# A change to a kernel

A Trainium2 kernel in raw Bass. Each change is traced through the code before it is run; then its result is given, and at the end why.

## The inputs

From the reference program:

~~~python
kernel_name = 'mk_flamingo_gated_d2_seqx_r4_a7a548'
~~~

The reference program's inputs, by name, type and shape:

~~~text
x: float32 [16, 256, 256]
ctx_1024: float32 [16, 256, 256]
g_xattn: float32 [2]
g_ffn: float32 [2]
L0_xattn_igate_w: float32 [8, 768]
L0_xattn_igate_b: float32 [8]
L0_xattn_fgate_w: float32 [8, 768]
L0_xattn_fgate_b: float32 [8]
L0_xattn_ln_scale: float32 [256]
L0_ffn_W_fc: float32 [1024, 256]
L0_ffn_b_fc: float32 [1024]
L0_ffn_A_fc: float32 [16, 256]
L0_ffn_B_fc: float32 [1024, 16]
L0_ffn_W_proj: float32 [256, 1024]
L0_ffn_b_proj: float32 [256]
L0_ffn_A_proj: float32 [16, 1024]
L0_ffn_B_proj: float32 [256, 16]
L1_xattn_Wq: float32 [256, 256]
L1_xattn_Wkv: float32 [256, 512]
L1_xattn_Wc: float32 [256, 256]
L1_ffn_router_w: float32 [256, 8]
L1_ffn_router_b: float32 [8]
L1_ffn_w1: float32 [8, 256, 512]
L1_ffn_b1: float32 [8, 512]
L1_ffn_w2: float32 [8, 512, 256]
L1_ffn_b2: float32 [8, 256]
L1_ffn_sw1: float32 [2, 256, 512]
L1_ffn_sb1: float32 [2, 512]
L1_ffn_sw2: float32 [2, 512, 256]
L1_ffn_sb2: float32 [2, 256]
~~~

## The kernel

This version passes the check below. Parts that the changes do not touch are left out, as marked.

~~~python
from contextlib import ExitStack
import numpy as np
import concourse.bass as bass
from concourse import mybir
from concourse.alu_op_type import AluOpType as ALU
F32 = mybir.dt.float32
F32R = mybir.dt.float32r
BF16 = mybir.dt.bfloat16
ACT = mybir.ActivationFunctionType
AX = mybir.AxisListType
RMAX = bass.bass_isa.ReduceOp.max
P = 128
# ... lines 13 to 21 left out
def after(engine, semaphore, value):
    if not isinstance(value, int) or value > 0:
        engine.wait_ge(semaphore, value)
def alone(engine, semaphore, value, passed):
    if not isinstance(value, int) or value > 0:
        engine.wait_ge(semaphore, value)
        engine.sem_inc(passed, 1)
def cleared_semaphores(nc, ctx, prefix):
# ... lines 30 to 32 left out
    def semaphore(name):
# ... lines 34 to 36 left out
class Chain:
    def __init__(self, engine, semaphore, per, passed=None):
        self.engine, self.semaphore, self.per, self.passed = engine, semaphore, per, passed
    def begin(self, n):
        self.base, self.step = n * self.per, 0
    def __call__(self, instruction):
        self.step += 1
        assert self.step <= self.per
        instruction.then_inc(self.semaphore, 1)
        if self.passed is None:
# ... lines 47 to 66 stand in the diff
    J = S // P
    LO = 32
    HALF = P // 2
class FirstInputs:
    def __init__(self, nc, ctx, sem, ctx_in, ctx_t, ln_scale, ln_s, m_dram):
        S, D, H, J = Mlstm.S, Mlstm.D, Mlstm.H, Mlstm.J
# ... lines 73 to 118 left out
        def sb(name, shape, dt=F32R):
            return ctx.enter_context(nc.sbuf_tensor("b_" + name, shape, dt))
        self.R, self.D, self.FF = rank, 256, w_fc_t.shape[2]
        self.KD, self.KF = self.D // P, self.FF // P
        self.G = 2 * rank
        self.WIDE = self.D + self.G
# ... lines 125 to 184 left out
    LAST = 2
    def __init__(self, nc, ctx, sem, tok_all, ident, m_dram):
        B, S, H, J = Mlstm.B, Mlstm.S, Mlstm.H, Mlstm.J
        def sb(name, shape):
            return ctx.enter_context(nc.sbuf_tensor("ar_" + name, shape, F32))
# ... lines 190 to 207 left out
        H, S, LO = Mlstm.H, Mlstm.S, Mlstm.LO
        for at, dst, placed in ((0, self.f, f_placed), (LO, self.gate_i, i_placed)):
# ... lines 210 to 234 left out
        step = Chain(dve, self.scan, 2)
# ... lines 236 to 239 left out
        step(dve.scalar_tensor_tensor(out=log_f, in0=f, scalar=0.0, in1=small, op0=ALU.min, op1=ALU.subtract))
# ... lines 241 to 255 left out
        rows, done = ((self.a, self.a_done), (self.thr, self.thr_done))[i]
# ... lines 257 to 272 left out
    B, S, H, J = Mlstm.B, Mlstm.S, Mlstm.H, Mlstm.J
# ... lines 274 to 277 left out
        sem = cleared_semaphores(nc, ctx, "a_")
        first = FirstInputs(nc, ctx, sem, ctx_in, ctx_t, ln_scale, lora.ln_s, m_dram)
        rows = GateRows(nc, ctx, sem, tok_all, ident, m_dram)
# ... lines 281 to 285 left out
    B, S, D, H, J, LO, HALF = Mlstm.B, Mlstm.S, Mlstm.D, Mlstm.H, Mlstm.J, Mlstm.LO, Mlstm.HALF
    T = 2 * J
    TOK = T * P
# ... lines 289 to 292 left out
        def sb(name, shape, dt=F32):
            return ctx.enter_context(nc.sbuf_tensor("ag_" + name, shape, dt))
        def bank(name, shape):
            return ctx.enter_context(nc.psum_tensor("ag_" + name, shape, F32))
        sem = cleared_semaphores(nc, ctx, "ag_")
# ... lines 298 to 321 left out
        padded, up_padded, down_hi_done, down_lo_done = sem("padded"), sem("up_padded"), sem("down_hi_done"), sem("down_lo_done")
# ... lines 323 to 565 left out
    B, S, D, H, DH, J = Mlstm.B, Mlstm.S, Mlstm.D, Mlstm.H, Mlstm.DH, Mlstm.J
# ... lines 567 to 580 left out
        def sb(name, shape, dt=F32):
            return ctx.enter_context(nc.sbuf_tensor("a_" + name, shape, dt))
# ... lines 583 to 617 left out
        b_zt_done, b_zt_hi_done, b_zt_lo_done = [sem(f"b_{k}") for k in ("zt_done", "zt_hi_done", "zt_lo_done")]
# ... lines 619 to 893 left out
    J, S, D, H = 2, 256, 256, 16
# ... lines 895 to 900 left out
        def sb(name, shape, dt=F32):
            return ctx.enter_context(nc.sbuf_tensor("c_" + name, shape, dt, side="right"))
        J, S, D = self.J, self.S, self.D
        self.ctx_t, self.parts = t["ctx_t"], (t["wq"], t["wk"], t["wv"], t["wc"])
# ... lines 905 to 925 left out
    D, FF, G, WIDE = lora.D, lora.FF, lora.G, lora.WIDE
    T = 4
    TOK = T * P
    CHUNKS = x_all.shape[1] // T
    KD, KF = D // P, FF // P
# ... lines 931 to 933 left out
    LAST = T - 1
    HT = lora.late_hn.shape[1]
    with ExitStack() as ctx:
        def sb(name, shape, dt=F32):
            return ctx.enter_context(nc.sbuf_tensor("b_" + name, shape, dt))
        def bank(name, shape):
            return ctx.enter_context(nc.psum_tensor("b_" + name, shape, F32))
        sem = cleared_semaphores(nc, ctx, "b_")
# ... lines 942 to 958 left out
        z_done, zt_done, zt_hi_done, zt_lo_done = sem("z_done"), sem("zt_done"), sem("zt_hi_done"), sem("zt_lo_done")
        low_done, low_hi_done, low_lo_done = sem("low_done"), sem("low_hi_done"), sem("low_lo_done")
        padded, sums_done, low2_kept = sem("padded"), sem("sums_done"), sem("low2_kept")
# ... lines 962 to 964 left out
        gelu_hi = sem("gelu_hi")
# ... lines 966 to 978 left out
        S = attn.S
# ... lines 980 to 1184 left out
            def before_last(n):
                split_zt(n + 1, range(0, 1))
                dve.wait_ge(x_added, 3 * T)
                for j in range(AT):
                    dve.bn_stats(a_stats[:, j, :], x_all[:, j, :]).then_inc(a_stats_done, 1)
                split_zt(n + 1, range(1, KD))
                for j in range(AT):
                    dve.wait_ge(a_stats_done, j + 1)
                    dve.bn_aggr(a_mv[:, j, :], a_stats[:, j, :]).then_inc(a_mv_done, 1)
                split_low(n + 1)
                low_weight(0, 1)
                keep_low2(n)
                low_weight(1, 0)
                first_norm(range(attn.J))
                gelus(n + 1)
# ... lines 1200 to 1365 left out
            outputs_last(CHUNKS - 1)
class RoutedRows:
# ... lines 1368 to 1378 stand in the diff
        self.banks = [ctx.enter_context(nc.psum_tensor(f"d_bank{i}", [P, 512], F32)) for i in range(self.EARLY)]
        self.zt_hi, self.zt_lo = [[self.tokens(u, part) for u in range(2)] for part in range(2)]
    def tokens(self, u, part):
        return self.e_hi[u][:].rearrange("p (k c t) -> p k c t", k=2, c=self.KD)[:, part]
def phase_attention(nc, x_all, ident, half_neg, attn, routed):
    B, S, D, H = 16, 256, 256, 16
# ... lines 1385 to 1387 left out
    PAIRS = H // 2
    K_MAX = K3 + 2
    OSLOT = 32
    QUAD = P // OSLOT
    QUADS = H // QUAD
    R = 3
# ... lines 1394 to 1399 left out
    with ExitStack() as ctx:
        def sb(name, shape, dt=F32):
            return ctx.enter_context(nc.sbuf_tensor("c_" + name, shape, dt))
        sem = cleared_semaphores(nc, ctx, "c_")
# ... lines 1404 to 1440 left out
        z_done, zt_done, zt_hi_done, zt_lo_done = sem("z_done"), sem("zt_done"), sem("zt_hi_done"), sem("zt_lo_done")
# ... lines 1442 to 1457 left out
        d_stats, d_mv, d_rstd = sb("d_stats", [P, routed.TILES, 6]), sb("d_mv", [P, routed.TILES, 2]), sb("d_rstd", [P, routed.TILES])
# ... lines 1459 to 1463 left out
            def load(n):
                after(sync, ct_lo_done, n - 1)
                sync.dma_start(c_raw[n % CR][:], ctx_t[:, :, n * S:(n + 1) * S]).then_inc(c_loaded[n % CR], 16)
# ... lines 1467 to 1621 left out
        def _(dve):
# ... lines 1623 to 1672 left out
            def routed_stats(some):
# ... lines 1674 to 1676 left out
                for t in some:
                    dve.wait_ge(d_stats_done, t + 1)
                    dve.bn_aggr(d_mv[:, t, :], d_stats[:, t, :]).then_inc(d_mv_done, 1)
# ... lines 1680 to 1686 stand in the diff
                dve.tensor_tensor(routed.zt_lo[r], d_zt_ps[r], routed.zt_hi[r], ALU.subtract).then_inc(d_zt_lo_done, 1)
# ... lines 1688 to 1939 left out
def moe_sizes(x_all, router_w, w2_in):
    class S:
        D, E, NE, FF = 256, router_w.shape[2], w2_in.shape[0], w2_in.shape[2] * P
        TILES = x_all.shape[1]
        T = 2
        TOK = T * P
        CHUNKS = TILES // T
        KD, KF = D // P, FF // P
# ... lines 1948 to 1960 stand in the diff
            return ctx.enter_context(nc.sbuf_tensor("d_" + name, shape, dt))
# ... lines 1962 to 1973 stand in the diff
            w2_hi, w2_lo = sb("w2_hi", [P, S.E, S.KF, S.D], F32R), sb("w2_lo", [P, S.E, S.KF, S.D], F32R)
            s1_hi, s1_lo = routed.w1_hi, routed.w1_lo
# ... lines 1976 to 1978 left out
            banks = routed.banks + [ctx.enter_context(nc.psum_tensor(f"d_bank{i}", [P, 512], F32)) for i in range(routed.EARLY, 8)]
            z_in_loaded = [sem(f"z_in_loaded{u}") for u in range(2)]
            e_loaded = [sem(f"e_loaded{u}") for u in range(2)]
        route = moe_route(nc, S, M, ctx, sem, x_all, tanh_g, ident, half_neg, routed, w1_in, router_b, b1_in, w2_in, z_rows, zt_kept)
        experts = moe_experts(nc, S, M, ctx, sem, route, ident, passed, w1_in, w2_in, b2_in, z_rows, y_rows, zt_kept)
        combine = moe_combine(nc, S, M, sem, route, experts, x_all, tanh_g, zt_kept, y_rows, out)
        block = ctx.enter_context(nc.Block())
        @block.sync
        def _(sync):
            route.sync(sync)
            experts.sync(sync)
            combine.sync(sync)
        @block.gpsimd
# ... lines 1992 to 1998 stand in the diff
            experts.scalar(act)
            combine.scalar(act)
# ... lines 2001 to 2010 left out
def moe_route(nc, S, M, ctx, sem_of, x_all, tanh_g, ident, half_neg, routed, w1_in, router_b, b1_in, w2_in, z_rows, zt_kept):
    E, NE, KD, KF, FF, D, T, TOK, TOP = S.E, S.NE, S.KD, S.KF, S.FF, S.D, S.T, S.TOK, S.TOP
    TILES, CHUNKS = S.TILES, S.CHUNKS
    HR, GR = 3, 4
# ... lines 2015 to 2018 left out
    PT = 2 * T
    GT = 4 * T
# ... lines 2021 to 2025 left out
    def sb(name, shape, dt=F32):
        return ctx.enter_context(nc.sbuf_tensor("dr_" + name, shape, dt))
    def sem(name):
# ... lines 2029 to 2035 stand in the diff
            return routed.tokens(u, part)
        return M.w2_hi[:, TURNED_AT[u], KD * part:KD * part + KD, :]
    def turned_all(engine, u):
        engine.wait_ge(zt_stored[u], 32 * ((CHUNKS - 1 - u) // ZR + 1))
        engine.wait_ge(gates_done, CHUNKS)
# ... lines 2041 to 2050 left out
    mean_var, rstd = [sb(f"mean_var{u}", [P, PT, 2]) for u in range(NR)], [sb(f"rstd{u}", [P, PT]) for u in range(NR)]
    gates, top = sb("gates", [P, GT, E]), sb("top", [P, GT, 8])
    top_i, top_f = sb("top_i", [P, GT, 8], mybir.dt.uint32), sb("top_f", [P, GT, TOP])
# ... lines 2054 to 2073 stand in the diff
        return M.banks[(n * KF + m) % HR] if isinstance(n, int) and n < MID else M.banks[m]
    def y_bank(n, u):
        return M.banks[7 if isinstance(n, int) and n < MID else 6 + u][:].rearrange("p (t d) -> p t d", t=T)
# ... lines 2077 to 2080 left out
    z_done, zt_done, zt_hi_done, zt_lo_done = sem("z_done"), sem("zt_done"), sem("zt_hi_done"), sem("zt_lo_done")
    gates_done, both_done, rank_done, pos_done, pos_kept = sem("gates_done"), sem("both_done"), sem("rank_done"), sem("pos_done"), sem("pos_kept")
    route, ranked = sem("route"), sem("ranked")
    hid_done, gelu_hi, gelu_full, gelu_lo = sem("hid_done"), sem("gelu_hi"), sem("gelu_full"), sem("gelu_lo")
    y_done, x_added = sem("y_done"), sem("x_added")
    scattered = [sem(f"scattered{i}") for i in range(2)]
# ... lines 2087 to 2093 stand in the diff
    ALL_SPLITS = list(SPLITS.values()) + [2, 3]
    def on_sync(sync):
        for dst, src in ((b1[:], b1_in), (rb[:], router_b.partition_broadcast(P))):
            sync.dma_start(dst, src).then_inc(small_loaded, 16)
        sync.dma_start(w2_raw, w2_in[E]).then_inc(shared_loaded, 16)
# ... lines 2099 to 2107 left out
        def load(n):
            sync.wait_ge(zt_stored[n % ZR], 32 * (n // ZR + 1))
            if n >= DIRECT + 2:
# ... lines 2111 to 2117 stand in the diff
                sync.dma_start(z_rows[bass.ds(row, TOK), :].rearrange("(t p) d -> p t d", p=P), zeros[:]).then_inc(padded, 16)
        for r in range(2):
# ... lines 2120 to 2136 left out
        at = [sync.value_load(M.tiles_at[:, 1, u:u + 1], min_val=0, max_val=(E + 1) * S.ROWS - TOK) for u in range(2)]
# ... lines 2138 to 2140 left out
        for u in range(2):
            sync.dma_start(M.z_in[u][:], z_rows[bass.ds(at[u], TOK), :].rearrange("(t p) d -> p t d", p=P)).then_inc(M.z_in_loaded[u], 16)
        for u in range(ZR):
            sync.wait_ge(zt_stored[u], 32 * ((CHUNKS - 1 - u) // ZR + 1))
    def on_gpsimd(pool):
        def rstds(q):
            pool.wait_ge(mv_done, PT * (q + 1))
            pool.tensor_scalar(rstd[q % NR][:], mean_var[q % NR][:, :, 1], LN_EPS, None, ALU.add).then_inc(var_eps, 1)
            pool.wait_ge(var_eps, q + 1)
            pool.tensor_tensor(rstd[q % NR][:], rstd[q % NR][:], half_neg[:, 0:PT], ALU.pow).then_inc(rstd_done, 1)
        def scatter(i):
# ... lines 2152 to 2167 stand in the diff
        pool.iota(expert[:], pattern=[[1, E]], base=0, channel_multiplier=0, allow_small_or_imprecise_dtypes=True)
        pool.iota(M.count[:], pattern=[[S.ROWS, E]], base=0, channel_multiplier=0, allow_small_or_imprecise_dtypes=True)
        pool.iota(base[:], pattern=[[S.ROWS, E + 1]], base=0, channel_multiplier=0, allow_small_or_imprecise_dtypes=True)
        pool.iota(tile_no[:], pattern=[[1, S.PAIR_TILES]], base=0, channel_multiplier=0, allow_small_or_imprecise_dtypes=True)
        pool.wait_ge(pool_ready, 1)
        pool.affine_select(out=above[:, 0, :], in_=above[:, 0, :], compare_op=ALU.is_gt, fill=0.0, base=0,
                           pattern=[[1, P]], channel_multiplier=-1).then_inc(pool_ready, 1)
        rstds(2)
        for h in range(CHUNKS):
            if h == 2:
                scatter(0)
            if PT * (h + 3) < TILES:
                rstds(h + 3)
            if h >= 2 and PT * (h - 2) < TILES:
                for i in range(max(1, PT * (h - 2)), PT * (h - 1)):
                    scatter(i)
    def on_scalar(act, turn_experts):
# ... lines 2185 to 2234 left out
    def on_vector(dve, turn_experts):
# ... lines 2236 to 2253 left out
        def hidden(n, m):
            dve.wait_ge(gelu_hi, n * KF + m + 1)
            dve.wait_ge(gelu_full, n * KF + m + 1)
            dve.tensor_tensor(g_lo[n % 2][:, m, :], g_full[:, m % GR, :], g_hi[n % 2][:, m, :], ALU.subtract).then_inc(gelu_lo, 1)
        def output(n):
# ... lines 2259 to 2265 stand in the diff
            step(dve.tensor_tensor(gates[:], gates_ps[g % 2][:, :, 1, :],
                                   rb[:].rearrange("p (a e) -> p a e", a=1).broadcast_to([P, GT, E]), ALU.add))
            step(dve.tensor_tensor(gates[:], gates_ps[g % 2][:, :, 0, :], gates[:], ALU.add))
            for t in range(GT):
                ins = dve.max(top[:, t, :], gates[:, t, :])
            step(ins)
            for t in range(GT):
                ins = dve.max_index(top_i[:, t, :], top[:, t, :], gates[:, t, :])
# ... lines 2274 to 2279 stand in the diff
                                   top_f[:].rearrange("p t (k a) -> p t k a", a=1).broadcast_to([P, GT, TOP, E]), ALU.is_equal))
            after(dve, rank_done, g - 1)
            dve.tensor_tensor(both[g % 2][:, 0:GT, :], pick[:, :, 0, :], pick[:, :, 1, :], ALU.add).then_inc(both_done, 1)
# ... lines 2283 to 2292 left out
        chain = Chain(dve, last, 48)
        chain.begin(0)
        def count_tiles():
            dve.tensor_copy(pad_i[:, 0:E], M.count[0:1, :]).then_inc(pads_done, 1)
            dve.tensor_copy(pad_i[:, E:E + 1], base[0:1, E:E + 1]).then_inc(pads_done, 1)
# ... lines 2298 to 2300 left out
            chain(dve.tensor_scalar(tiles[:], tiles[:], ROUND, ROUND, ALU.add, ALU.subtract))
            chain(dve.tensor_copy(ends[:, 0:1], zero1[:, 0:1]))
# ... lines 2303 to 2330 stand in the diff
        def split_first(u):
            dve.wait_ge(first_hi, 2 * (u + 1))
# ... lines 2333 to 2337 left out
        for done in (stats_done, mv_done, z_done):
            dve.sem_inc(done, PT)
# ... lines 2340 to 2348 left out
        for h in range(CHUNKS):
# ... lines 2350 to 2378 left out
            if h == 8:
                count_tiles()
# ... lines 2381 to 2387 stand in the diff
                place_tiles(range(E // 2, E))
                write_tables()
        turn_experts(dve)
        output(CHUNKS - 1)
    def on_tensor(pe, turn_experts):
# ... lines 2393 to 2487 left out
        first = MID + 2
        loops = (CHUNKS - 1 - first) // 2
# ... lines 2490 to 2499 left out
    stage = Stage()
    stage.sync, stage.gpsimd, stage.scalar, stage.vector, stage.tensor = on_sync, on_gpsimd, on_scalar, on_vector, on_tensor
    stage.small_loaded, stage.scattered, stage.split_lo, stage.tables_done = small_loaded, scattered, split_lo, tables_done
    stage.gelu_lo, stage.y_done, stage.x_added, stage.exp_done, stage.den, stage.diff = gelu_lo, y_done, x_added, exp_done, den, diff
    return stage
def moe_experts(nc, S, M, ctx, sem_of, route, ident, passed, w1_in, w2_in, b2_in, z_rows, y_rows, zt_kept):
    E, KD, KF, FF, D, T, TOK = S.E, S.KD, S.KF, S.FF, S.D, S.T, S.TOK
    HR, AHEAD = 4, 2
    ORDER = (("load_w", 3), ("begin", 1), ("split_w", 2), ("load", 4), ("turn_in", 2), ("first", 1), ("second", 0))
    def sem(name):
        return sem_of("e_" + name)
    def one(name, shape, dt=F32):
        return ctx.enter_context(nc.sbuf_tensor(f"de_{name}", shape, dt))
    def sb(name, shape, dt=F32):
        return [one(f"{name}{u}", shape, dt) for u in range(2)]
# ... lines 2515 to 2520 stand in the diff
    first_kept = one("first_kept", [P, 2 * KD * TOK], F32R)
# ... lines 2522 to 2527 left out
    z_loaded, w_loaded = [sem(f"z_loaded{u}") for u in range(2)], [sem(f"w_loaded{u}") for u in range(2)]
    stored = [sem(f"stored{u}") for u in range(2)]
    w_hi_done, w_lo_done = sem("w_hi_done"), sem("w_lo_done")
    zt_done, zt_hi_done, zt_lo_done = sem("zt_done"), sem("zt_hi_done"), sem("zt_lo_done")
# ... lines 2532 to 2537 stand in the diff
        return 16 * (i // 2) if isinstance(i, int) else 8 * (i - u)
    def prepared(i):
        return isinstance(i, int) and i < AHEAD
    def turned_before(i):
        return isinstance(i, int) and i == 0
    def turn_act(act, i=0, u=0):
        act.wait_ge(zt_done, i + 1)
# ... lines 2545 to 2549 left out
    def turn_pe(pe, i=0, u=0):
# ... lines 2551 to 2558 left out
        mm.then_inc(zt_done, 1)
    def on_sync(sync):
        def load_w(i, u):
            if prepared(i):
                return
            if isinstance(i, int) and i < 2 * AHEAD:
                sync.wait_ge(route.split_lo, E)
            after(sync, w_lo_done, i - 3)
            e = sync.value_load(M.tiles_at[:, 0, bass.ds(i, 1)], min_val=0, max_val=E - 1)
            sync.dma_start(w_raw[u][:], w1_in[bass.ds(e, 1)].rearrange("e p f -> p (e f)")).then_inc(w_loaded[u], 16)
# ... lines 2569 to 2575 stand in the diff
                    load_kept(n)
            if isinstance(i, int) and i == AHEAD:
                sync.dma_start(s1_raw, w1_in[S.NE - 1, :, 0:KD * FF].rearrange("p (c f) -> p c f", c=KD)).then_inc(last_loaded, 16)
                load_kept(0)
# ... lines 2580 to 2593 stand in the diff
            alone(pool, gelu_lo, KF * (i - 1), passed)
            pool.tensor_copy(bias[u][:], w_raw[u][:, KD * FF:KD * FF + KF]).then_inc(w_hi_done, 1)
# ... lines 2596 to 2609 stand in the diff
            for e in range(E + 1, S.NE):
                pool.tensor_tensor(shared, shared, out_bias[:, e, :], ALU.add).then_inc(bias_shared, 1)
                pool.wait_ge(bias_shared, e - E)
            pool.tensor_scalar(shared, shared, 1.0 / (S.NE - E), None, ALU.mult).then_inc(bias_shared, 1)
            pool.wait_ge(bias_shared, S.NE - E)
            add_bias(range(E // 2))
        def add_bias(some):
# ... lines 2617 to 2623 stand in the diff
                turn_act(act, i, u)
        def gelu(i, u, m):
            act.wait_ge(hid_done, KF * i + m + 1)
            after(act, gelu_lo, KF * (i - 1) + m + 1)
            if m == 0:
                if prepared(i):
                    act.wait_ge(route.gelu_lo, KF * S.CHUNKS)
                    act.wait_ge(route.y_done, S.CHUNKS - 1 + i)
# ... lines 2632 to 2634 left out
        def begin(i, u):
            gelu(i, u, 0)
        def first(i, u):
            for m in range(1, KF):
                gelu(i, u, m)
            if isinstance(i, int) and i == LAST_TILE - 1:
                act.wait_ge(last_loaded, 16)
                act.activation(M.s1_hi[:], s1_raw, ACT.Copy).then_inc(last_hi, 1)
        pipeline(act, S.PAIR_TILES, ORDER, {"begin": begin, "turn_in": turn_in, "first": first})
# ... lines 2644 to 2681 stand in the diff
                turn_pe(pe, i, u)
# ... lines 2683 to 2689 left out
        def begin(i, u):
            pe.wait_ge(zt_lo_done, i + 1)
            if prepared(i):
                pe.wait_ge(route.split_lo, E)
            else:
                pe.wait_ge(w_lo_done, i - 1)
            hidden(i, u, 0)
        def first(i, u):
            for m in range(1, KF):
                hidden(i, u, m)
        def second(i, u):
            e = pe.value_load(M.tiles_at[:, 0, bass.ds(i, 1)], min_val=0, max_val=E - 1)
            if prepared(i):
                pe.wait_ge(route.split_lo, E + 2)
                pe.wait_ge(route.x_added, S.CHUNKS - 1 + i)
            after(pe, y_copied, i - 1)
            pe.wait_ge(gelu_lo, KF * (i + 1))
            for t in range(T):
                cols = slice(t * P, (t + 1) * P)
                for m in range(KF):
                    hi, lo = [w[:, bass.ds(e, 1), m, :].rearrange("p e f -> p (e f)") for w in (M.w2_hi, M.w2_lo)]
                    mm = three_passes(pe, y_ps[u][:, t, :], (g_hi[u][:, m, cols], g_lo[u][:, m, cols]), (hi, lo), m == 0, m == KF - 1)
            mm.then_inc(y_done, 1)
        pipeline(pe, S.PAIR_TILES, ORDER, {"begin": begin, "turn_in": turn_in, "first": first, "second": second})
    stage = Stage()
    stage.sync, stage.gpsimd, stage.scalar, stage.vector, stage.tensor = on_sync, on_gpsimd, on_scalar, on_vector, on_tensor
    stage.turn_act, stage.turn_dve, stage.turn_pe = turn_act, turn_dve, turn_pe
    stage.kept_at, stage.kept_loaded, stage.stored, stage.last_lo = kept_at, kept_loaded, stored, last_lo
    stage.gelu_lo, stage.y_done, stage.y_copied = gelu_lo, y_done, y_copied
    return stage
def moe_combine(nc, S, M, sem_of, route, experts, x_all, tanh_g, zt_kept, y_rows, out):
    E, NE, KD, KF, FF, D, T, TOK, TOP = S.E, S.NE, S.KD, S.KF, S.FF, S.D, S.T, S.TOK, S.TOP
    CHUNKS = S.CHUNKS
    HR, GR = 4, 4
    RR = 4
    HEAD = 3
    LAST = CHUNKS - 1
    def sem(name):
        return sem_of("c_" + name)
# ... lines 2729 to 2731 left out
    rows = [M.w2_lo[:, u].bitcast(F32) for u in range(RR)]
    hid = M.banks[0:HR]
    y = [M.banks[6 + u][:].rearrange("p (t d) -> p t d", t=T) for u in range(2)]
    gathered = [sem(f"gathered{u}") for u in range(RR)]
    x_stored, prob_done = sem("x_stored"), sem("prob_done")
    hid_done, gelu_hi, gelu_full, gelu_lo = sem("hid_done"), sem("gelu_hi"), sem("gelu_full"), sem("gelu_lo")
    y_done, weighed, x_added = sem("y_done"), sem("weighed"), sem("x_added")
# ... lines 2739 to 2744 stand in the diff
            if n >= HEAD + 2:
                sync.wait_ge(hid_done, KF * (n - 1))
            sync.dma_start(kept[n].bitcast(F32), zt_kept[n].rearrange("p k t -> p (k t)")).then_inc(kept_loaded[n % 2], 16)
        def store(n):
            sync.wait_ge(x_added, n + 1)
            sync.dma_start(out_tiles[:, T * n:T * (n + 1), :], x_all[:, T * n:T * (n + 1), :]).then_inc(x_stored, 16)
# ... lines 2751 to 2777 stand in the diff
        for n in range(CHUNKS):
            for m in range(KF):
# ... lines 2780 to 2784 left out
                act.activation(g_hi[n % 2][:, m, :], hid[m % HR][:, 0:TOK], ACT.Gelu, bias=b1[:, NE - 1, m:m + 1]).then_inc(gelu_hi, 1)
    def on_vector(dve):
        chain = Chain(dve, prob_done, 4)
        chain.begin(0)
        def probabilities():
            second = M.prob[:, :, 1:2].rearrange("p t a -> p (t a)")
            first = M.prob[:, :, 0:1].rearrange("p t a -> p (t a)")
            dve.wait_ge(route.exp_done, 1)
# ... lines 2793 to 2796 left out
        def hidden(n):
            for m in range(KF):
                dve.wait_ge(gelu_hi, n * KF + m + 1)
# ... lines 2800 to 2806 stand in the diff
            dve.scalar_tensor_tensor(out=xs, in0=rows[n % RR][:, t * TOP + k, :], scalar=M.prob[:, T * n + t, k:k + 1], in1=xs,
                                     op0=ALU.mult, op1=ALU.add).then_inc(weighed, 1)
# ... lines 2809 to 2812 left out
        def outputs_last(t):
            dve.wait_ge(weighed, T * TOP * CHUNKS)
# ... lines 2815 to 2837 left out
    def on_tensor(pe):
# ... lines 2839 to 2868 left out
        loops = (CHUNKS - HEAD) // 2
# ... lines 2870 to 2874 left out
        for n in range(HEAD + 2 * loops, CHUNKS + 1):
            if n < CHUNKS:
# ... lines 2877 to 2883 stand in the diff
        stored = ctx.enter_context(nc.semaphore("stored"))
# ... lines 2885 to 2887 left out
        def _(sync):
            for c in range(4):
                sync.dma_start(ov[:, 8 * c:8 * c + 8, :], x_all[:, 8 * c:8 * c + 8, :]).then_inc(stored, 16)
            sync.wait_ge(stored, 64)
def flamingo_kernel(nc, t, out, phases="ABCD"):
    with ExitStack() as ctx:
        x_all = ctx.enter_context(nc.sbuf_tensor("x_all", [P, 32, 256], F32))
        tanh_g = ctx.enter_context(nc.sbuf_tensor("tanh_g", [P, 4], F32))
        ident = ctx.enter_context(nc.sbuf_tensor("ident", [P, P], F32))
        half_neg = ctx.enter_context(nc.sbuf_tensor("half_neg", [P, 8], F32))
        passed = ctx.enter_context(nc.semaphore("passed"))
# ... lines 2899 to 2957 left out
~~~

## The check

Each version is built for the chip and then run in the instruction-level simulator with its race detector on. The run must end, and the outputs must be finite and agree with the reference within bounds. A version can fail by a data race, a semaphore race, a deadlock, NaN or inf, wrong values, a read of memory that it has not written, or a refusal by the build. The simulator fills memory that was never written with NaN and refuses most reads of bytes that still belong to an earlier tile.

## Change 1, to the kernel above

~~~diff
--- before.py
+++ after.py
@@ -47,20 +47,20 @@
             self.engine.wait_ge(self.semaphore, self.base + self.step)
         else:
             alone(self.engine, self.semaphore, self.base + self.step, self.passed)
-def pipeline(engine, count, order, parts, head=3):
+def pipeline(engine, count, order, parts, head=3, per=2):
     offsets = [offset for _, offset in order]
-    loops = (count - max(offsets) - head) // 2
+    loops = (count - max(offsets) - head) // per
     def step(n, u):
         for name, offset in order:
             if name in parts and not (isinstance(n, int) and not 0 <= n + offset < count):
-                parts[name](n + offset, (u + offset) % 2)
+                parts[name](n + offset, (u + offset) % per)
     for n in range(-max(offsets), head):
-        step(n, n % 2)
+        step(n, n % per)
     with engine.Fori(0, loops) as i:
-        for k in range(2):
-            step(2 * i + (head + k), (head + k) % 2)
-    for n in range(head + 2 * loops, count - min(offsets)):
-        step(n, n % 2)
+        for k in range(per):
+            step(per * i + (head + k), (head + k) % per)
+    for n in range(head + per * loops, count - min(offsets)):
+        step(n, n % per)
 class Mlstm:
     B, S, D, H = 16, 256, 256, 8
     DH = D // H
@@ -1368,11 +1368,13 @@
     TILES = 4
     EARLY = 3
     E, KD, FF = 8, 2, 512
+    D = 256
+    WIDE = D + 2
     def __init__(self, nc, ctx, router_w, w1_in):
         def sb(name, shape, dt=F32R):
             return ctx.enter_context(nc.sbuf_tensor("d_" + name, shape, dt))
         self.router_w, self.w1_in = router_w, w1_in[self.E, :, 0:self.KD * self.FF].rearrange("p (c f) -> p c f", c=self.KD)
-        self.z = sb("z0", [P, self.TILES, 256], F32)
+        self.z = sb("z0", [P, self.TILES, self.WIDE], F32)
         self.w1_hi, self.w1_lo = sb("sw1_hi", [P, self.KD, self.FF]), sb("sw1_lo", [P, self.KD, self.FF])
         self.rw = sb("rw", [P, self.KD, 2, self.E])
         self.e_hi = [sb(f"e_hi{u}", [P, self.KD * self.FF]) for u in range(2)]
@@ -1680,7 +1682,7 @@
             def routed_norm(some):
                 dve.wait_ge(d_rstd_done, 1)
                 for t in some:
-                    dve.tensor_scalar(routed.z[:, t, :], x_all[:, t, :], d_mv[:, t, 0:1], d_rstd[:, t:t + 1],
+                    dve.tensor_scalar(routed.z[:, t, 0:D], x_all[:, t, :], d_mv[:, t, 0:1], d_rstd[:, t:t + 1],
                                       ALU.subtract, ALU.mult).then_inc(d_z_done, 1)
             def routed_lo(r):
                 dve.wait_ge(d_zt_hi_done, r + 1)
@@ -1948,13 +1950,15 @@
         TOP = 2
         ROWS = (TILES + T) * P
         PAIR_TILES = TOP * TILES // T + E - 1
+        WIDE = RoutedRows.WIDE
+        PAIRS = TOP * TILES * P
     return S
 class Stage:
     pass
 def phase_moe(nc, x_all, tanh_g, ident, half_neg, passed, routed, router_w, router_b, w1_in, b1_in, w2_in, b2_in, out):
     S = moe_sizes(x_all, router_w, w2_in)
-    z_rows = nc.dram_tensor("d_z_rows", [(S.E + 1) * S.ROWS, S.D], F32, kind="Internal").ap()
-    y_rows = nc.dram_tensor("d_y_rows", [S.PAIR_TILES * S.TOK, S.D], F32, kind="Internal").ap()
+    z_rows = nc.dram_tensor("d_z_rows", [(S.E + 1) * S.ROWS, S.WIDE], F32, kind="Internal").ap()
+    y_rows = nc.dram_tensor("d_y_rows", [S.PAIRS + S.TOP * S.TOK, S.D], F32, kind="Internal").ap()
     zt_kept = nc.dram_tensor("d_zt_kept", [S.CHUNKS, P, 2, S.KD * S.TOK], F32, kind="Internal").ap()
     with ExitStack() as ctx:
         def sb(name, shape, dt=F32):
@@ -1962,12 +1966,12 @@
         sem = cleared_semaphores(nc, ctx, "d_")
         class M:
             prob = sb("prob", [P, S.TILES, S.TOP])
-            pos = sb("pos", [P, S.TILES, S.TOP], mybir.dt.int32)
+            tile_expert = sb("tile_expert", [P, S.PAIR_TILES])
             count = sb("count", [P, S.E])
             tiles_at = sb("tiles_at", [1, 2, S.PAIR_TILES], mybir.dt.int32)
             half_tanh = sb("half_tanh", [P, 1])
             b1 = sb("b1", [P, S.NE, S.KF])
-            z_in = [sb(f"z_in{u}", [P, S.T, S.D]) for u in range(2)]
+            z_in = [sb(f"z_in{u}", [P, S.T, S.WIDE]) for u in range(2)]
             e_raw = [sb(f"e_raw{u}", [P, S.KD * S.FF + S.KF]) for u in range(2)]
             e_hi, e_lo = routed.e_hi, [sb(f"e_lo{u}", [P, S.KD * S.FF], F32R) for u in range(2)]
             e_bias = [sb(f"e_bias{u}", [P, S.KF]) for u in range(2)]
@@ -1992,7 +1996,6 @@
         def _(pool):
             route.gpsimd(pool)
             experts.gpsimd(pool)
-            combine.gpsimd(pool)
         @block.scalar
         def _(act):
             route.scalar(act, experts.turn_act)
@@ -2029,7 +2032,12 @@
         return sem_of("r_" + name)
     MID = CHUNKS // 2
     def z_tile(i):
+        return z_row(i)[:, 0:D]
+    def z_row(i):
         return routed.z[:, i, :] if i < routed.TILES else z[:, i - routed.TILES, :]
+    def z_cols(first, count, col):
+        tiles = routed.z[:, first:first + count] if first < routed.TILES else z[:, first - routed.TILES:first - routed.TILES + count]
+        return tiles[:, :, col:col + 1]
     TURNED_AT = (None, None, 4, 5, 6, 7)
     def tokens_at(u, part):
         if u < 2:
@@ -2054,20 +2062,20 @@
     pick = sb("pick", [P, GT, TOP, E])
     both = [sb(f"both{u}", [P, GT + 1, E], BF16) for u in range(2)]
     row, row_k = sb("row", [P, GT, E]), sb("row_k", [P, GT, TOP, E])
-    pos_all, past_region = sb("pos_all", [P, TILES, TOP]), sb("past_region", [P, E, TILES, TOP])
+    pos_all = sb("pos_all", [P, TILES, TOP])
     pos_i = sb("pos_i", [P, TILES * TOP], I32)
     diff, den = sb("diff", [P, TILES]), sb("den", [P, TILES])
     w2_hi, w2_lo, g_full, g_hi, g_lo = M.s2_hi, M.s2_lo, M.g_full, M.g_hi, M.g_lo
-    zeros = sb("zeros", [P, T, D])
+    zeros = sb("zeros", [P, T, S.WIDE])
     tile_no = sb("tile_no", [P, S.PAIR_TILES])
     cnt, tiles, ends = sb("cnt", [P, E]), sb("tiles", [P, E]), sb("ends", [P, E + 1])
     base, base_step = sb("base", [P, E + 1]), sb("base_step", [P, E])
-    past = sb("past", [1, E, S.PAIR_TILES])
-    tab = sb("tab", [1, 2, S.PAIR_TILES])
+    past = sb("past", [P, E, S.PAIR_TILES])
+    tab = sb("tab", [P, 2, S.PAIR_TILES])
     zero1 = sb("zero1", [P, E])
     pad_i = sb("pad_i", [1, E + 1], I32)
-    with nc.sbuf_tensor("dr_z", [P, TILES - routed.TILES, D], F32) as z:
-        w2_raw = z[:, TILES - 2 * PT:TILES - PT, :]
+    with nc.sbuf_tensor("dr_z", [P, TILES - routed.TILES, S.WIDE], F32) as z:
+        w2_raw = z[:, TILES - 2 * PT:TILES - PT, 0:D]
     zt_ps = [M.banks[4 + u][:].rearrange("p (c t) -> p c t", c=KD) for u in range(2)]
     route_ps = [M.banks[i][:].rearrange("p (t e) -> p t e", e=E) for i in (3, 6)]
     def hid_bank(n, m):
@@ -2087,7 +2095,7 @@
     zt_stored, zt_loaded = [sem(f"zt_stored{u}") for u in range(ZR)], [sem(f"zt_loaded{u}") for u in range(2)]
     weights_loaded = [sem(f"weights_loaded{i}") for i in range(len(LOADED))]
     split_hi, first_hi, split_lo, tables_done = sem("split_hi"), sem("first_hi"), sem("split_lo"), sem("tables_done")
-    padded, zeros_set = sem("padded"), sem("zeros_set")
+    padded, zeros_set, tokens_set = sem("padded"), sem("zeros_set"), sem("tokens_set")
     diff_done, exp_done, last, pads_done = sem("diff_done"), sem("exp_done"), sem("last"), sem("pads_done")
     SPLITS = {(8, 1): 6, (8, 3): 7, (9, 1): 4, (9, 3): 5, (10, 1): 0, (10, 3): 1}
     FIRST_TILES = {(14, 1): 0, (14, 3): 1}
@@ -2111,7 +2119,7 @@
                 sync.wait_ge(hid_done, KF * (n - 1))
             sync.dma_start(zt_in[n % 2][:].rearrange("p k c t -> p k (c t)").bitcast(F32), zt_kept[n]).then_inc(zt_loaded[n % 2], 16)
         def clear_rows(some):
-            sync.wait_ge(zeros_set, 1)
+            sync.wait_ge(zeros_set, 3)
             sync.wait_ge(pads_done, 2)
             for e in some:
                 row = sync.value_load(pad_i[:, e:e + 1], min_val=0, max_val=(E + 1) * S.ROWS - TOK)
@@ -2152,16 +2160,23 @@
             group, place = i // GT, i % GT
             if place == 0:
                 pool.wait_ge(pos_done, group + 1)
+                pool.wait_ge(tokens_set, 2)
             apart = 5 * place // 2 if group == GROUPS - 1 else place
             pool.wait_ge(gelu_hi, KF * (2 * group + 3) + apart if i > 0 else 2 * KF)
             for k in range(TOP):
                 at = TOP * i + k
-                pool.indirect_dma_start(z_rows, bass.IndirectOffsetOnAxis(ap=pos_i[:, at:at + 1], axis=0), z_tile(i),
+                pool.indirect_dma_start(z_rows, bass.IndirectOffsetOnAxis(ap=pos_i[:, at:at + 1], axis=0), z_row(i),
                                         None).then_inc(scattered[2 * i // TILES], 16)
         pool.sem_inc(var_eps, 1)
         pool.sem_inc(rstd_done, 1)
         pool.memset(above[:], 1.0).then_inc(pool_ready, 1)
-        pool.memset(zeros[:], 0.0).then_inc(zeros_set, 1)
+        pool.memset(zeros[:, :, 0:D], 0.0).then_inc(zeros_set, 1)
+        pool.memset(zeros[:, :, D + 1:], -1.0).then_inc(zeros_set, 1)
+        pool.iota(zeros[:, :, D:D + 1], pattern=[[2 * P, T], [0, 1]], base=S.PAIRS + 1, channel_multiplier=2,
+                  allow_small_or_imprecise_dtypes=True).then_inc(zeros_set, 1)
+        for first, count in ((0, routed.TILES), (routed.TILES, TILES - routed.TILES)):
+            pool.iota(z_cols(first, count, D), pattern=[[2 * P, count], [0, 1]], base=2 * P * first + 1, channel_multiplier=2,
+                      allow_small_or_imprecise_dtypes=True).then_inc(tokens_set, 1)
         for u in range(2):
             pool.memset(both[u][:], 0.0)
         rstds(1)
@@ -2259,7 +2274,7 @@
             dve.wait_ge(y_done, n + 1)
             xs = x_all[:, T * n:T * (n + 1), :]
             dve.scalar_tensor_tensor(out=xs, in0=y_bank(n, n % 2), scalar=M.half_tanh[:, 0:1], in1=xs, op0=ALU.mult, op1=ALU.add).then_inc(x_added, 1)
-        step, after_pick = Chain(dve, route, 6), Chain(dve, ranked, 4)
+        step, after_pick = Chain(dve, route, 8), Chain(dve, ranked, 4)
         def choose(g):
             step.begin(g)
             dve.wait_ge(gates_done, GT // T * (g + 1))
@@ -2274,6 +2289,10 @@
             step(ins)
         def mark(g):
             step(dve.tensor_copy(top_f[:], top_i[:, :, 0:TOP]))
+            begun = max(0, routed.TILES - GT * g)
+            if begun > 0:
+                step(dve.tensor_copy(z_cols(GT * g, begun, D + 1), top_i[:, 0:begun, 0:1]))
+            step(dve.tensor_copy(z_cols(GT * g + begun, GT - begun, D + 1), top_i[:, begun:, 0:1]))
             dve.tensor_tensor(diff[:, GT * g:GT * (g + 1)], top[:, :, 1:2].rearrange("p t a -> p (t a)"),
                               top[:, :, 0:1].rearrange("p t a -> p (t a)"), ALU.subtract).then_inc(diff_done, 1)
             step(dve.tensor_tensor(pick[:], expert[:].rearrange("p (a b e) -> p a b e", a=1, b=1).broadcast_to([P, GT, TOP, E]),
@@ -2303,28 +2322,25 @@
             chain(dve.tensor_tensor_scan(ends[:, 1:E + 1], tiles[:], zero1[:], 0.0, ALU.add, ALU.add))
         def mark_tiles():
             for e in range(E):
-                ins = dve.tensor_scalar(past[:, e, :], tile_no[0:1, :], ends[0:1, e + 1:e + 2], None, ALU.is_ge)
+                ins = dve.tensor_scalar(past[:, e, :], tile_no[:], ends[:, e + 1:e + 2], None, ALU.is_ge)
             chain(ins)
             chain(dve.scalar_tensor_tensor(out=base[:, 0:E], in0=ends[:, 0:E], scalar=-float(TOK), in1=base[:, 0:E], op0=ALU.mult, op1=ALU.add))
             chain(dve.tensor_tensor(base_step[:], base[:, 1:E + 1], base[:, 0:E], ALU.subtract))
-            dve.tensor_scalar(tab[:, 1, :], tile_no[0:1, :], float(TOK), None, ALU.mult)
-        def past_regions():
-            for e in range(1, E):
-                dve.tensor_scalar(past_region[:, e], pos_all[:], float(e * S.ROWS), base_step[:, e - 1:e], ALU.is_ge, ALU.mult)
+            dve.tensor_scalar(tab[:, 1, :], tile_no[:], float(TOK), None, ALU.mult)
+        def begin_tables():
             chain(dve.tensor_copy(tab[:, 0, :], past[:, 0, :]))
         def place_tiles(some):
             for e in some:
                 if e > 0:
                     dve.tensor_tensor(tab[:, 0, :], tab[:, 0, :], past[:, e, :], ALU.add)
-                    dve.tensor_tensor(pos_all[:], pos_all[:], past_region[:, e], ALU.subtract)
-                chain(dve.scalar_tensor_tensor(out=tab[:, 1, :], in0=past[:, e, :], scalar=base_step[0:1, e:e + 1], in1=tab[:, 1, :],
+                chain(dve.scalar_tensor_tensor(out=tab[:, 1, :], in0=past[:, e, :], scalar=base_step[:, e:e + 1], in1=tab[:, 1, :],
                                                op0=ALU.mult, op1=ALU.add))
         def write_tables():
-            dve.tensor_copy(M.pos[:], pos_all[:])
-            chain(dve.scalar_tensor_tensor(out=past[:, 0, :], in0=tile_no[0:1, :], scalar=-float(TOK), in1=past[:, E - 1, :], op0=ALU.mult, op1=ALU.mult))
+            chain(dve.scalar_tensor_tensor(out=past[:, 0, :], in0=tile_no[:], scalar=-float(TOK), in1=past[:, E - 1, :], op0=ALU.mult, op1=ALU.mult))
             chain(dve.tensor_tensor(tab[:, 1, :], tab[:, 1, :], past[:, 0, :], ALU.add))
             chain(dve.tensor_scalar(tab[:, 0, :], tab[:, 0, :], float(E - 1), None, ALU.min))
-            dve.tensor_copy(M.tiles_at[:], tab[:]).then_inc(tables_done, 1)
+            chain(dve.tensor_copy(M.tile_expert[:], tab[:, 0, :]))
+            dve.tensor_copy(M.tiles_at[:], tab[0:1]).then_inc(tables_done, 1)
         def split(e):
             dve.wait_ge(split_hi, ALL_SPLITS.index(e) + 1)
             dve.tensor_tensor(M.w2_lo[:, e], M.w2_lo[:, e].bitcast(F32), M.w2_hi[:, e], ALU.subtract).then_inc(split_lo, 1)
@@ -2381,7 +2397,7 @@
             if h == 9:
                 mark_tiles()
             if h == 10:
-                past_regions()
+                begin_tables()
             if h == 11:
                 place_tiles(range(0, E // 2))
             if h == 12:
@@ -2515,6 +2531,8 @@
     z, w_raw, w_hi, w_lo, bias = M.z_in, M.e_raw, M.e_hi, M.e_lo, M.e_bias
     zt_hi, zt_lo = sb("zt_hi", [P, KD, TOK], F32R), sb("zt_lo", [P, KD, TOK], F32R)
     ys = sb("ys", [P, T, D])
+    OR = 4
+    chosen, to_row = one("chosen", [P, T]), [one(f"to_row{r}", [P, T], mybir.dt.int32) for r in range(OR)]
     out_bias = one("out_bias", [P, S.NE, D])
     last_raw = one("last_raw", [P, KD * FF])
     s1_raw, s2_raw = last_raw[:].rearrange("p (c f) -> p c f", c=KD), last_raw[:].rearrange("p (m d) -> p m d", m=KF)
@@ -2532,6 +2550,7 @@
     bias_loaded, bias_shared = sem("bias_loaded"), sem("bias_shared")
     hid_done, gelu_full, gelu_hi, gelu_lo = sem("hid_done"), sem("gelu_full"), sem("gelu_hi"), sem("gelu_lo")
     y_done, y_copied = sem("y_done"), sem("y_copied")
+    chosen_done, rows_known = sem("chosen_done"), sem("rows_known")
     last_loaded, last_hi, last_lo = sem("last_loaded"), sem("last_hi"), sem("last_lo")
     kept_loaded = [sem(f"kept_loaded{u}") for u in range(2)]
     def before_last(i, u):
@@ -2569,7 +2588,14 @@
         def load_kept(n):
             after(sync, kept_loaded[n % 2], 16 * (n // 2))
             sync.dma_start(kept_at[n].bitcast(F32), zt_kept[n].rearrange("p k t -> p (k t)")).then_inc(kept_loaded[n % 2], 16)
-        def store(i, u):
+        def load(i, u):
+            if prepared(i):
+                return
+            sync.wait_ge(zt_done, i - 1)
+            sync.wait_ge(rows_known, i - 1)
+            row = sync.value_load(M.tiles_at[:, 1, bass.ds(i, 1)], min_val=0, max_val=(E + 1) * S.ROWS - TOK)
+            sync.dma_start(z[u][:], z_rows[bass.ds(row, TOK), :].rearrange("(t p) d -> p t d", p=P)).then_inc(z_loaded[u], 16)
+        def load_late(i, u):
             if isinstance(i, int) and i == LAST_TILE - 1:
                 sync.wait_ge(hid_done, KF * LAST_TILE)
                 for n in (1, 2):
@@ -2580,14 +2606,13 @@
             if isinstance(i, int) and i == LAST_TILE - 2:
                 sync.wait_ge(last_lo, 1)
                 sync.dma_start(s2_raw, w2_in[S.NE - 1]).then_inc(last_loaded, 16)
-            sync.wait_ge(y_copied, i + 1)
-            sync.dma_start(y_rows[bass.ds(i * TOK, TOK), :].rearrange("(t p) d -> p t d", p=P), ys[u][:]).then_inc(stored[u], 16)
         for u in range(2):
             sync.wait_ge(M.z_in_loaded[u], 16)
         sync.dma_start(out_bias[:], b2_in.rearrange("e d -> (e d)").partition_broadcast(P).rearrange("p (e d) -> p e d", e=S.NE)).then_inc(bias_loaded, 16)
-        pipeline(sync, S.PAIR_TILES, ORDER, {"load_w": load_w, "second": store})
+        pipeline(sync, S.PAIR_TILES, ORDER, {"load_w": load_w, "load": load, "second": load_late})
     def on_gpsimd(pool):
-        def split_w(i, u):
+        def split_w(i, r):
+            u = r % 2
             if prepared(i):
                 return
             alone(pool, w_loaded[u], before_last(i, u), passed)
@@ -2596,14 +2621,12 @@
             pool.tensor_copy(w_hi[u][:], w_raw[u][:, 0:KD * FF]).then_inc(w_hi_done, 1)
             if isinstance(i, int) and i == AHEAD:
                 add_bias(range(E // 2, E))
-        def load(i, u):
-            if prepared(i):
-                return
-            alone(pool, zt_done, i - 1, passed)
-            row = pool.value_load(M.tiles_at[:, 1, bass.ds(i, 1)], min_val=0, max_val=(E + 1) * S.ROWS - TOK)
-            pool.dma_start(z[u][:], z_rows[bass.ds(row, TOK), :].rearrange("(t p) d -> p t d", p=P)).then_inc(z_loaded[u], 16)
-            if isinstance(i, int) and i == AHEAD:
-                share_bias()
+        def scatter(i, r):
+            alone(pool, rows_known, i + 1, passed)
+            alone(pool, y_copied, i + 1, passed)
+            for t in range(T):
+                pool.indirect_dma_start(y_rows, bass.IndirectOffsetOnAxis(ap=to_row[r][:, t:t + 1], axis=0), ys[r % 2][:, t, :],
+                                        None).then_inc(stored[r % 2], 16)
         def share_bias():
             shared = out_bias[:, E, :]
             pool.wait_ge(bias_loaded, 16)
@@ -2617,7 +2640,8 @@
             shared = out_bias[:, E, :]
             for e in some:
                 pool.tensor_tensor(out_bias[:, e, :], out_bias[:, e, :], shared, ALU.add).then_inc(bias_shared, 1)
-        pipeline(pool, S.PAIR_TILES, ORDER, {"split_w": split_w, "load": load})
+        share_bias()
+        pipeline(pool, S.PAIR_TILES, (("split_w", 2), ("scatter", -1)), {"split_w": split_w, "scatter": scatter}, per=OR)
     def on_scalar(act):
         def turn_in(i, u):
             if not turned_before(i):
@@ -2644,38 +2668,49 @@
         act.wait_ge(last_loaded, 32)
         act.activation(M.s2_hi[:], s2_raw, ACT.Copy).then_inc(last_hi, 1)
     def on_vector(dve):
-        def split_w(i, u):
+        def split_w(i, r):
+            u = r % 2
             if prepared(i):
                 return
             dve.wait_ge(w_hi_done, 2 * (i - 1))
             dve.tensor_tensor(w_lo[u][:], w_raw[u][:, 0:KD * FF], w_hi[u][:], ALU.subtract).then_inc(w_lo_done, 1)
-        def turn_in(i, u):
+        def turn_in(i, r):
+            u = r % 2
             if not turned_before(i):
                 turn_dve(dve, i, u)
+            if prepared(i):
+                dve.wait_ge(M.z_in_loaded[u], 16)
+            else:
+                dve.wait_ge(z_loaded[u], before_last(i, u))
+            dve.tensor_tensor(chosen[:], z[u][:, :, D + 1], M.tile_expert[:, bass.ds(i, 1)].broadcast_to([P, T]), ALU.is_equal).then_inc(chosen_done, 1)
+            dve.wait_ge(chosen_done, i + 1)
+            after(dve, stored[u], 2 * before_last(i, u) - 16 * T)
+            dve.tensor_tensor(to_row[r][:], z[u][:, :, D], chosen[:], ALU.subtract).then_inc(rows_known, 1)
         def low_part(i, u, m):
             dve.wait_ge(gelu_hi, KF * i + m + 1)
             dve.wait_ge(gelu_full, KF * i + m + 1)
             dve.tensor_tensor(g_lo[u][:, m, :], g_full[:, m, :], g_hi[u][:, m, :], ALU.subtract).then_inc(gelu_lo, 1)
-        def begin(i, u):
-            low_part(i, u, 0)
-        def first(i, u):
+        def begin(i, r):
+            low_part(i, r % 2, 0)
+        def first(i, r):
             for m in range(1, KF):
-                low_part(i, u, m)
+                low_part(i, r % 2, m)
         def split_last(k, low, raw, high):
             dve.wait_ge(last_hi, k + 1)
             dve.tensor_tensor(low[:], raw, high[:], ALU.subtract).then_inc(last_lo, 1)
-        def second(i, u):
+        def second(i, r):
+            u = r % 2
             if isinstance(i, int) and i == LAST_TILE - 2:
                 split_last(0, M.s1_lo, s1_raw, M.s1_hi)
             dve.wait_ge(y_done, i + 1)
-            after(dve, stored[u], before_last(i, u))
+            after(dve, stored[u], T * before_last(i, u))
             if isinstance(i, int) and i == 0:
                 dve.wait_ge(bias_shared, S.NE)
             e = dve.value_load(M.tiles_at[:, 0, bass.ds(i, 1)], min_val=0, max_val=E - 1)
             dve.tensor_tensor(ys[u][:], y_ps[u], out_bias[:, bass.ds(e, 1), :].broadcast_to([P, T, D]), ALU.add).then_inc(y_copied, 1)
             if isinstance(i, int) and i == LAST_TILE - 1:
                 split_last(1, M.s2_lo, s2_raw, M.s2_hi)
-        pipeline(dve, S.PAIR_TILES, ORDER, {"begin": begin, "split_w": split_w, "turn_in": turn_in, "first": first, "second": second})
+        pipeline(dve, S.PAIR_TILES, ORDER, {"begin": begin, "split_w": split_w, "turn_in": turn_in, "first": first, "second": second}, per=OR)
     def on_tensor(pe):
         def turn_in(i, u):
             if not turned_before(i):
@@ -2739,6 +2774,7 @@
     last_done, last_added = sem("last_done"), sem("last_added")
     y_last = [y[LAST % 2][:, 0, :]] + [hid[t][:, 0:D] for t in range(1, T)]
     out_tiles = out.rearrange("b (j p) d -> p (b j) d", p=P)
+    pairs = y_rows[0:S.PAIRS, :].rearrange("(t p k) d -> p t k d", p=P, k=TOP)
     def on_sync(sync):
         def load(n):
             sync.wait_ge(kept_loaded[n % 2], 16 * (n // 2))
@@ -2751,27 +2787,26 @@
         def store_last(t):
             sync.wait_ge(last_added, t + 1)
             sync.dma_start(out_tiles[:, T * LAST + t, :], x_all[:, T * LAST + t, :]).then_inc(x_stored, 16)
+        def load_rows(n):
+            after(sync, weighed, T * TOP * (n - RR + 1))
+            sync.dma_start(rows[n % RR].rearrange("p (t k) d -> p t k d", t=T), pairs[:, T * n:T * (n + 1)]).then_inc(gathered[n % RR], 16)
         sync.wait_ge(experts.y_done, S.PAIR_TILES)
         for n in range(HEAD, HEAD + 2):
             load(n)
+        for u in range(2):
+            sync.wait_ge(experts.stored[u], 16 * T * ((S.PAIR_TILES + 1 - u) // 2))
+        for n in range(2):
+            load_rows(n)
         for n in range(CHUNKS):
             if n + 2 >= HEAD + 2 and n + 2 < CHUNKS:
                 load(n + 2)
+            if n + 2 < CHUNKS:
+                load_rows(n + 2)
             if n >= 1:
                 store(n - 1)
         for t in range(T):
             store_last(t)
         sync.wait_ge(x_stored, 16 * (CHUNKS - 1 + T))
-    def on_gpsimd(pool):
-        for u in range(2):
-            pool.wait_ge(experts.stored[u], 16 * ((S.PAIR_TILES + 1 - u) // 2))
-        for n in range(CHUNKS):
-            after(pool, weighed, T * TOP * (n - RR + 1))
-            for t in range(T):
-                after(pool, gelu_hi, KF * n + (KF // T) * (t if n < LAST else 0) - 1)
-                for k in range(TOP):
-                    pool.indirect_dma_start(rows[n % RR][:, t * TOP + k, :], None, y_rows,
-                                            bass.IndirectOffsetOnAxis(ap=M.pos[:, T * n + t, k:k + 1], axis=0)).then_inc(gathered[n % RR], 16)
     def on_scalar(act):
         act.wait_ge(experts.gelu_lo, KF * S.PAIR_TILES)
         act.wait_ge(experts.y_done, S.PAIR_TILES)
@@ -2800,7 +2835,7 @@
                 dve.wait_ge(gelu_full, n * KF + m + 1)
                 dve.tensor_tensor(g_lo[n % 2][:, m, :], g_full[:, m % GR, :], g_hi[n % 2][:, m, :], ALU.subtract).then_inc(gelu_lo, 1)
         def weigh_one(n, k, t):
-            dve.wait_ge(gathered[n % RR], 16 * T * TOP * (n // RR + 1))
+            dve.wait_ge(gathered[n % RR], 16 * (n // RR + 1))
             if k > 0:
                 dve.wait_ge(weighed, T * (TOP * n + k))
             xs = x_all[:, T * n + t, :]
@@ -2877,7 +2912,7 @@
                 hidden(n, n % 2, kept[n])
             outputs(n - 1, (n - 1) % 2)
     stage = Stage()
-    stage.sync, stage.gpsimd, stage.scalar, stage.vector, stage.tensor = on_sync, on_gpsimd, on_scalar, on_vector, on_tensor
+    stage.sync, stage.scalar, stage.vector, stage.tensor = on_sync, on_scalar, on_vector, on_tensor
     return stage
 def phase_store(nc, x_all, out):
     with ExitStack() as ctx:
~~~

### Trace

1. Diff, in order.
   - `pipeline` gains `per=2`.
   - `RoutedRows.WIDE = 258`; `routed.z`, `dr_z`, `zeros`, `z_in` and `z_rows` widen from 256 to 258 columns. `routed_norm` and `z_tile` write only `0:D`.
   - `y_rows` becomes `PAIRS + TOP*TOK` rows. `M.pos` goes and `M.tile_expert` comes.
   - `z_row` and `z_cols` are new; `past_region` goes; `past` and `tab` take P partitions.
   - `zeros_set` is waited at 3; `tokens_set` is new, waited at 2 in `scatter`.
   - Iotas write column 256. `mark` copies the first choice into column 257. `Chain(dve, route, 6)` becomes `8`.
   - Table steps are regrouped on `last` (limit 48).
   - Experts: `load` moves to sync. Pool scatters `ys` with `to_row[r]`, and `stored` counts 32 per tile. DVE computes `chosen`, and `to_row` with four slots.
   - Combine: pool's part goes. Sync's `load_rows` loads `rows`, and `gathered` counts 16 per chunk.

2. `pipeline` with per=4. PAIR_TILES = 2*32/2 + 7 = 39. DVE: max offset 4, loops = (39-4-3)//4 = 8, so n runs -4..2, then 3..34, then 35..38. Pool: offsets 2 and -1, loops = 34//4 = 8, so n runs -2..2, 3..34, 35..39. Scatter covers i = 0..38. The slot `(u + offset) % per` equals i mod 4, so `r % 2` equals i mod 2. The integer cases (i = 0, 1, 2, and 36, 37 for `LAST_TILE` if it is 38) lie outside the loop. The counts agree.

3. Column 256. Three zero-tile instructions increment `zeros_set`, and the wait is for 3. Two iotas increment `tokens_set`, and the wait is for 2. `z_cols(4, 28, D)` addresses `z[:, 0:28]`. Does it hit `w2_raw`, which lives in z tiles 24..27? `w2_raw` takes `0:D` and the iota takes column D, so the bytes are disjoint.

4. Column 257. `z_cols(GT*g, begun, D + 1)` with GT = 8 and routed.TILES = 4. For g = 0: begun = 4, so tiles 0..3 in `routed.z` and 4..7 in `z`. For g = 1: begun = max(0, 4-8) = 0, so tiles 8..15 in `z`. Every tile's column is written before `pos_done` can follow from the picks of that group. Addresses are in bounds.

5. The chain around those copies. `Chain.begin(n)` sets `self.base, self.step = n * self.per, 0`. Each call increments the semaphore by 1 and, with `passed` None, runs `self.engine.wait_ge(self.semaphore, self.base + self.step)`. So every group must make exactly `per` calls, or the next base is wrong. Calls before the change: in `choose`, two adds, `max`, `max_index` (4); in `mark`, `top_f` and `pick` (6 in all). That equals the old per of 6. The unprinted lines of the group code can hold no further `step` call, since `assert self.step <= self.per` would have stopped the old build at a seventh.

6. Calls after the change, by group.
   - g = 0: 4 + `top_f` + the `begun > 0` copy + the second copy + `pick` = 8. The waits run 1..8 and the semaphore ends at 8.
   - g = 1: `begun` is 0, so `if begun > 0:` emits nothing. Calls: 4 + 1 + 1 + 1 = 7. Base 8, waits 9..15, and the semaphore ends at 15.
   - g = 2: base 16. The first add brings the semaphore to 16, then DVE waits for 16 + 1 = 17.

   Can anything else supply the missing increment? `route = sem("route")` is advanced in the printed code only by this chain, on DVE. The chain was exactly balanced at six per group before, and the diff adds no `sem_inc` on it. The one engine that would make the next increment is the one waiting. The assert does not help, because it only catches too many calls. DVE stops in group 2 for good.

7. Is group 2 reached? TILES = 32 and GT = 8 give four groups, and `turned_all` and `scatter` need all of them. The loops over h are unrolled Python, so h enters as a plain integer. Yes, on every schedule.

8. `last` chain: the limit is 48 with one `begin(0)`, so fewer or more calls up to the limit stay consistent. `past_regions` already held one chain call, now in `begin_tables`; `write_tables` adds one. Whether the unprinted calls leave the total at 48 or below cannot be counted fully. Printed calls in `mark_tiles` (3), `begin_tables` (1), `place_tiles` (8) and `write_tables` (4) make 16, far from the limit.

9. Expert rows. First choice: column 256 holds 2*token+1, minus 1 gives 2*token; the second choice gives 2*token+1. `pairs` reads `(t p k)`, which matches. Padding gives at most PAIRS + 511, inside PAIRS + 512. `to_row` reuse waits for 32*(i//2) - 32, which is tile i-4 stored. `ys` reuse waits for 32*(i//2), which is tile i-2 stored.

10. Padding rows of two neighbouring tiles: tiles i-1 and i that both hold padding can write the same rows past `PAIRS`. `scatter(i)` is ordered after tile i-2's `stored`, not after i-1's. The Trainium skill states that DMAs on one queue are not ordered in their writes, so this is an open write-write overlap. It lies in the expert stage, after step 6's stop.

11. `z_in` reload on sync: `zt_done` i-1 and `rows_known` i-1 cover both readers of slot u, the transposes and the two DVE reads of tile i-2. `load_rows` waits on `weighed` for the slot's earlier chunk, and both `stored` totals (20 and 19 tiles, 32 each) precede the first load. These close.

12. Legality: the new operands are SBUF fp32 or int32 tiles. Iota and indirect DMA are already used on Pool. `past_region` frees 2048 bytes per partition, against 112 bytes on `dr_z`, the tensor `z` (28*8 = 224), and small additions. No build refusal shows.

13. Weighing. Step 6 is certain on every schedule and comes in the routing stage, before the overlap of step 10 could occur. DVE would wait for `route` 17 with the value at 16, Pool would then wait for `pos_done`, and sync for the scatters. The forecast is a deadlock.

Verdict before the run: it deadlocks (chance of passing: 3 in 100).

### Result

The version deadlocked.

~~~text
DeadlockException: Deadlock detected!
simulate(): machine quiescent with 53 timeline(s) still parked — deadlock:
  core 0 I-10944: parked on SemWait { wait: SyncWait { sync_type: semaphore, id: 120, ant_name: Some("d_r_zt_lo_done"), wait_mode: sem_ge_imm, wait_value: Some(15), wait_reg: None }, receive_overhead_ns: 0 }
  core 0 I-11703: parked on SemWait { wait: SyncWait { sync_type: semaphore, id: 124, ant_name: Some("d_r_pos_done"), wait_mode: sem_ge_imm, wait_value: Some(3), wait_reg: None }, receive_overhead_ns: 8 }
  core 0 I-12197: parked on SemWait { wait: SyncWait { sync_type: semaphore, id: 131, ant_name: Some("d_r_gelu_lo"), wait_mode: sem_ge_imm, wait_value: Some(24), wait_reg: None }, receive_overhead_ns: 8 }
  core 0 I-13205: parked on SemWait { wait: SyncWait { sync_type: semaphore, id: 126, ant_name: Some("d_r_route"), wait_mode: sem_ge_imm, wait_value: Some(17), wait_reg: None }, receive_overhead_ns: 7 }
[cut]
~~~

## Trying a fix

Steps 5 and 6 found it: DVE is parked on `d_r_route` at 17, after group 1's seven calls; Pool's `d_r_pos_done` 3 follows; the list is cut. A repair can make the calls per group equal; six preserves unprinted waits. Step 10's write overlap can be closed by a wait on the preceding tile's `stored`.

~~~diff
--- before.py
+++ after.py
@@ -2275,5 +2275,5 @@
             xs = x_all[:, T * n:T * (n + 1), :]
             dve.scalar_tensor_tensor(out=xs, in0=y_bank(n, n % 2), scalar=M.half_tanh[:, 0:1], in1=xs, op0=ALU.mult, op1=ALU.add).then_inc(x_added, 1)
-        step, after_pick = Chain(dve, route, 8), Chain(dve, ranked, 4)
+        step, after_pick = Chain(dve, route, 6), Chain(dve, ranked, 4)
         def choose(g):
             step.begin(g)
@@ -2292,6 +2292,6 @@
             begun = max(0, routed.TILES - GT * g)
             if begun > 0:
-                step(dve.tensor_copy(z_cols(GT * g, begun, D + 1), top_i[:, 0:begun, 0:1]))
-            step(dve.tensor_copy(z_cols(GT * g + begun, GT - begun, D + 1), top_i[:, begun:, 0:1]))
+                dve.tensor_copy(z_cols(GT * g, begun, D + 1), top_i[:, 0:begun, 0:1])
+            dve.tensor_copy(z_cols(GT * g + begun, GT - begun, D + 1), top_i[:, begun:, 0:1])
             dve.tensor_tensor(diff[:, GT * g:GT * (g + 1)], top[:, :, 1:2].rearrange("p t a -> p (t a)"),
                               top[:, :, 0:1].rearrange("p t a -> p (t a)"), ALU.subtract).then_inc(diff_done, 1)
@@ -2625,4 +2625,5 @@
             alone(pool, rows_known, i + 1, passed)
             alone(pool, y_copied, i + 1, passed)
+            alone(pool, stored[(r + 1) % 2], 8 * T * (i + r % 2), passed)
             for t in range(T):
                 pool.indirect_dma_start(y_rows, bass.IndirectOffsetOnAxis(ap=to_row[r][:, t:t + 1], axis=0), ys[r % 2][:, t, :],
~~~

Every group makes six chained calls, so its base is right. The copies read `top_i` after its wait, and the later `pick` step and `pos_done` follow them on DVE. The new Pool wait asks for 16 * (i + r % 2), exactly the other parity's tiles through i - 1, all issued already, so it adds no cycle. The expert and combine stages have not run yet, and their left-out lines are the remaining risk. Chance of passing: 77 in 100.

The patched version failed with a data race.

~~~text
RaceCondition: Single-core race (core 0)
WRITE(de_chosen) without proper synchronization with prior op READ(de_chosen) which is DVE instruction #1523, but this WRITE is only synchronized with DVE instructions through #1522.
Prior Instruction I-13547 : DVE TensorTensor wait:S[d_e_chosen_done]>=1 out=[dt.int32@de_to_row0_set:[[2, 128], [1, 2]]] in=[dt.float32@d_z_in0_set+256:[[516, 128], [258, 2]], dt.float32@de_chosen_set:[[2, 128], [1, 2]]] op=AluOpType.subtract  update:S[d_e_rows_known]++1
Current Instruction I-13554 : DVE TensorTensor wait:S[d_z_in_loaded1]>=16 out=[dt.float32@de_chosen_set:[[2, 128], [1, 2]]] in=[dt.float32@d_z_in1_set+257:[[516, 128], [258, 2]], dt.float32@d_tile_expert_set+1:[[39, 128], [0, 2]]] op=AluOpType.is_equal  update:S[d_e_chosen_done]++1
~~~

### A second try, on top of the first

The run shows that the first fault is gone: DVE has passed the routing stage and is in the experts' `turn_in`. Another fault, which the deadlock hid, now shows. `chosen` has one slot. For tile 0, `to_row[r]` is computed from `chosen` by DVE instruction 1523, which raises `rows_known`. For tile 1, the `is_equal` write of `chosen` waits only for `M.z_in_loaded[1]`; with `chosen_done` 1 already awaited, DVE is synchronized only through instruction 1522, the previous write. Program order on DVE does not close this write after read. The change's two new `tensor_tensor` lines set it off. A repair has to supply a wait for `rows_known` at i before the write. That orders it after tile i - 1's read in every iteration, without a second slot.

~~~diff
--- before.py
+++ after.py
@@ -2684,4 +2684,5 @@
             else:
                 dve.wait_ge(z_loaded[u], before_last(i, u))
+            after(dve, rows_known, i)
             dve.tensor_tensor(chosen[:], z[u][:, :, D + 1], M.tile_expert[:, bass.ds(i, 1)].broadcast_to([P, T]), ALU.is_equal).then_inc(chosen_done, 1)
             dve.wait_ge(chosen_done, i + 1)
~~~

Before tile i, DVE has issued exactly i increments of `rows_known`, so the wait ends and covers the last read of `chosen`. `after` skips it for integer 0, waits for the plain number with the other integers and takes the loop's register expression inside the loop. The slots of `to_row` and `ys` are already guarded by `stored`. The risk lies in later parts not yet reached: the loads that lost the wait for `y_copied`, and the combine stage's left-out lines. Chance of passing: 77 in 100.

The patched version passed the check.

The run confirms that six calls per group, the wait for `rows_known` and the wait for `stored` pass together; the patched version was not run on a chip. The patch cures the `route` and `chosen` faults. It gives up the overlap between neighbouring tiles' scatters, and no run tested that wait alone, so its need is not proven. The first try's "six preserves unprinted waits" guesses at left-out lines. The second try's "has to supply a wait for `rows_known`" is too strict: with two slots for `chosen`, the wait for `chosen_done` made for tile i would already cover tile i - 1's read before tile i + 1 writes that slot.

## Why change 1 failed

The rule comes from the code of `Chain`: every group that another group follows has to make exactly `per` calls. In the earlier passing kernel all groups made the same six calls, which protected these lines. A chip would hang as well, since the awaited increment lies behind the wait on the same engine.

The second fault's rule comes from the race detector: a DVE write to a slot that an earlier DVE compute instruction reads needs a wait or an explicit drain that covers that reader, for example a wait on the increment of that reader or of a later DVE compute instruction; a wait on the slot's earlier writer does not cover the read. The earlier kernel had no `chosen`, so these lines had no such reuse.

The trace in hindsight. The forecast was right. Steps 5 and 6 decided it; the message's 17 is step 6's number.

Step 12 is false in "112 bytes": two extra fp32 columns on 28 tiles are 28*8 = 224 bytes, as its own bracket says.

Step 7 rested partly on left-out lines of the h loop; the message confirms that group 2 is reached. Step 8's total stayed uncounted. The first message's first line is sync's wait for `d_r_zt_lo_done` 15, which stands before its waits for the scatters, so step 13's "sync for the scatters" is wrong.

Step 9 checked the reuse of `to_row` and `ys` but not that of `chosen`, and the first try's forecast missed it too. The first try's run stopped there, at tile 1.

Step 10's fault, two tiles in flight writing the same padding rows, was never shown by a run, since the wait that closes it came in with the first try. In the patched version `scatter(i)` is ordered after tile i - 1's `stored`. `pairs` takes only `y_rows[0:S.PAIRS, :]`, so no printed line reads the padding rows.

To carry over. When a change puts a counted chain call under a Python condition that differs between groups, count the calls of each group against the fixed `per`; an assert on too many calls does not catch a group with too few. Then check each new one-slot buffer for a wait that covers its last reader, on the same engine too.
